# A change to a kernel

A Trainium2 kernel in raw Bass. Each change is traced through the code before it is run; then its result is given, and at the end why.

## The reference

~~~python
import numpy as np
import jax
import jax.numpy as jnp
def _softmax(x, axis=-1):
    return jax.nn.softmax(x, axis=axis)
def _gelu(x):
    return jax.nn.gelu(x, approximate=True)
def _silu(x):
    return jax.nn.silu(x)
def _sigmoid(x):
    return jax.nn.sigmoid(x)
def _layernorm(x, axis=-1, eps=1e-05):
    m = jnp.mean(x, axis=axis, keepdims=True)
    v = jnp.var(x, axis=axis, keepdims=True)
    return (x - m) / jnp.sqrt(v + eps)
def _scatter_add(tgt, idx, src, axis=0):
    return tgt.at[idx].add(src)
def _segment_sum(src, seg, n):
    return jax.ops.segment_sum(src, seg, n)
kernel_name = 'mk_adj_ffn_d1_adj_r2_ceec9e'
def setup_inputs(seed: int=0):
    np.random.seed(seed)
    _w = jnp.asarray
    def _rec_inputs():
        import jax
        import jax.numpy as jnp
        _gk = jax.random.key(seed)
        x = -0.0005207 + 1.001 * jax.random.normal(jax.random.fold_in(_gk, 1), (8192, 128), jnp.float32)
        _a = jax.random.bernoulli(jax.random.fold_in(_gk, 2), 0.00195312, (8192, 8192))
        _a = jnp.logical_or(_a, jnp.swapaxes(_a, -1, -2))
        _a = jnp.logical_or(_a, jnp.eye(8192, dtype=bool))
        _af = _a.astype(jnp.float32)
        _af = _af * jax.random.uniform(jax.random.fold_in(_gk, 3), (8192, 8192), jnp.float32, 0.05, 2.05)
        adj = _af
        return (x, adj)
    x, adj = _rec_inputs()
    def _L0_gnn_setup():
        import jax, jax.numpy as jnp
        import numpy as np
        N = 4096
        D = 128
        CUTOFF = 1.0
        MU = 1.0
        SIGMA = 0.5
        def sensitivity(r, mu, sigma):
            return jnp.exp(-(1.0 / r - 1.0 / mu) ** 2 / (2.0 * sigma * sigma))
        key = jax.random.key(seed)
        k_z, k_d, k_w = jax.random.split(key, 3)
        z = jax.random.normal(k_z, (N, D), dtype=jnp.float32)
        dist_matrix = jax.random.uniform(k_d, (N, N), dtype=jnp.float32) * 2.0 + 0.05
        W = jax.random.normal(k_w, (D, D), dtype=jnp.float32)
        B = jnp.zeros((D,), dtype=jnp.float32)
        return {'z': z, 'dist_matrix': dist_matrix, 'W': W, 'B': B}
    _L0_gnn_all = _L0_gnn_setup()
    _L0_gnn_in = {k: v for k, v in _L0_gnn_all.items() if k in ('W', 'B')}
    del _L0_gnn_all
    def _L0_ffn_setup():
        import jax, jax.numpy as jnp
        import numpy as np
        B, S, H, F, E, K = (8, 2048, 128, 256, 16, 2)
        EPS = 1e-05
        key = jax.random.key(seed)
        ks = jax.random.split(key, 9)
        sc = 0.02
        return {'x': jax.random.normal(ks[0], (B, S, H), dtype=jnp.float32), 'gate_w': jax.random.normal(ks[1], (H, E), dtype=jnp.float32) * sc, 'gate_b': jnp.zeros((E,), dtype=jnp.float32), 'w1': jax.random.normal(ks[2], (E, H, F), dtype=jnp.float32) * sc, 'b1': jnp.zeros((E, F), dtype=jnp.float32), 'w2': jax.random.normal(ks[3], (E, F, H), dtype=jnp.float32) * sc, 'b2': jnp.zeros((E, H), dtype=jnp.float32), 'gamma': jnp.ones((H,), dtype=jnp.float32), 'beta': jnp.zeros((H,), dtype=jnp.float32)}
    _L0_ffn_all = _L0_ffn_setup()
    _L0_ffn_in = {k: v for k, v in _L0_ffn_all.items() if k in ('gate_w', 'gate_b', 'w1', 'b1', 'w2', 'b2', 'gamma', 'beta')}
    del _L0_ffn_all
    return {'x': x, 'adj': adj, 'L0_gnn_W': _L0_gnn_in['W'], 'L0_gnn_B': _L0_gnn_in['B'], 'L0_ffn_gate_w': _L0_ffn_in['gate_w'], 'L0_ffn_gate_b': _L0_ffn_in['gate_b'], 'L0_ffn_w1': _L0_ffn_in['w1'], 'L0_ffn_b1': _L0_ffn_in['b1'], 'L0_ffn_w2': _L0_ffn_in['w2'], 'L0_ffn_b2': _L0_ffn_in['b2'], 'L0_ffn_gamma': _L0_ffn_in['gamma'], 'L0_ffn_beta': _L0_ffn_in['beta']}
def reference(x, adj, L0_gnn_W, L0_gnn_B, L0_ffn_gate_w, L0_ffn_gate_b, L0_ffn_w1, L0_ffn_b1, L0_ffn_w2, L0_ffn_b2, L0_ffn_gamma, L0_ffn_beta):
    import jax
    import jax.numpy as jnp
    def _L0_gnn_ref(z, dist_matrix, W, B):
        import jax, jax.numpy as jnp
        import numpy as np
        N = 4096
        D = 128
        CUTOFF = 1.0
        MU = 1.0
        SIGMA = 0.5
        def sensitivity(r, mu, sigma):
            return jnp.exp(-(1.0 / r - 1.0 / mu) ** 2 / (2.0 * sigma * sigma))
        msg = z @ W + B
        sens = sensitivity(dist_matrix, MU, SIGMA)
        weights = jnp.where(dist_matrix < CUTOFF, sens, 0.0)
        return weights @ msg
    def _L0_ffn_ref(x, gate_w, gate_b, w1, b1, w2, b2, gamma, beta):
        import jax, jax.numpy as jnp
        import numpy as np
        B, S, H, F, E, K = (8, 2048, 128, 256, 16, 2)
        EPS = 1e-05
        gate_logits = x @ gate_w + gate_b
        topk_vals, topk_idx = jax.lax.top_k(gate_logits, K)
        topk_w = jax.nn.softmax(topk_vals, axis=-1)
        h = jax.nn.relu(jnp.einsum('bsh,ehf->bsef', x, w1) + b1)
        expert_out = jnp.einsum('bsef,efh->bseh', h, w2) + b2
        sel = jnp.take_along_axis(expert_out, topk_idx[:, :, :, None], axis=2)
        moe = jnp.sum(topk_w[..., None] * sel, axis=2)
        y = x + moe
        mu = jnp.mean(y, axis=-1, keepdims=True)
        var = jnp.var(y, axis=-1, keepdims=True)
        return (y - mu) / jnp.sqrt(var + EPS) * gamma + beta
    x = x + _L0_gnn_ref(_layernorm(x, axis=-1), adj, L0_gnn_W, L0_gnn_B)
    x = x + _L0_ffn_ref(_layernorm(x, axis=-1)[None], L0_ffn_gate_w, L0_ffn_gate_b, L0_ffn_w1, L0_ffn_b1, L0_ffn_w2, L0_ffn_b2, L0_ffn_gamma, L0_ffn_beta)[0]
    return x
_drawn_inputs = setup_inputs
def setup_inputs(seed=0):
    import zlib
    import numpy as np
    out = dict(_drawn_inputs(seed))
    spreads = {'L0_gnn_B': (0.0, 0.335),
     'L0_ffn_gate_b': (0.0, 0.8),
     'L0_ffn_b1': (0.0, 2.0),
     'L0_ffn_b2': (0.0, 2.0),
     'L0_ffn_gamma': (1.0, 0.6),
     'L0_ffn_beta': (0.0, 0.8)}
    factors = {'L0_ffn_gate_w': 8.0, 'L0_ffn_w1': 8.0, 'L0_ffn_w2': 8.0}
    for name, (base, spread) in spreads.items():
        noise = np.random.default_rng([zlib.crc32(name.encode()), seed]).standard_normal(out[name].shape)
        drawn = base * np.exp(spread * noise) if base else spread * noise
        out[name] = jnp.asarray(drawn.astype(out[name].dtype))
    for name, factor in factors.items():
        out[name] = (out[name] * factor).astype(out[name].dtype)
    return out
~~~

## The kernel

This version passes the check below. Parts that the changes do not touch are left out, as marked.

~~~python
import math
import concourse.bass as bass
from concourse import mybir
from contextlib import ExitStack
F32 = mybir.dt.float32
I32 = mybir.dt.int32
U32 = mybir.dt.uint32
ALU = mybir.AluOpType
ACT = mybir.ActivationFunctionType
AX = mybir.AxisListType
P = 128
EPS = 1e-5
TINY = 1e-18
PEAK = math.exp(-2.0)
def gnn_moe_kernel(nc, x, adj, gnn_w, gnn_b, gate_w, gate_b, w1, b1, w2, b2, gamma, beta, out):
    N, D = x.shape
    E, _, F = w1.shape
    FT = F // P
    K = 2
    TB = 4
    ROWS = TB * P
    GROUPS = N // ROWS
    JC = 512
    CHUNKS = N // JC
    RING = 8
    PAIRS = JC // (2 * P)
    PPG = CHUNKS * PAIRS
    STEPS = GROUPS * PPG
    WSLOTS = 3
    TSLOTS = 3
    X_PARTS = RING // 2
    BEHIND = 2
    PARTS_OF = GROUPS // X_PARTS
    SQUARE_LEAD, LOG_LEAD, MASK_LEAD = 2, 3, 4
    assert PAIRS == 2 and CHUNKS % RING == 0 and RING % 2 == 0
    BATCHES = (8, 6, 2)
    TILES = (2, 2, 1)
    UR = [t * P for t in TILES]
    UW = max(UR)
    FIRST = [sum(BATCHES[:b]) for b in range(len(BATCHES) + 1)]
    assert FIRST[-1] == GROUPS
    REGION = [n * ROWS + u for n, u in zip(BATCHES, UR)]
    BASE = [sum(E * r + u for r, u in zip(REGION[:b], UR)) for b in range(len(BATCHES) + 1)]
    UNITS = [K * n * ROWS // u + E for n, u in zip(BATCHES, UR)]
    UNIT0 = [sum(UNITS[:b]) for b in range(len(BATCHES) + 1)]
    NU = UNIT0[-1]
    MOST = max(UNITS)
    KB = K * TB
    W1, W2, B2, B1 = 0, F, F + FT * D, F + FT * D + D
    BLOB = B1 + FT
    adj_v = adj.rearrange("(g b p) j -> p g b j", b=TB, p=P)
    out_v = out.rearrange("(g b p) d -> p g b d", b=TB, p=P)
    x_v = x.rearrange("(t p) d -> p t d", p=P)
    rows_in = nc.dram_tensor("rows_in", [BASE[-1], D], F32).ap()
    rows_out = [nc.dram_tensor(f"rows_out{b}", [n * UR[b], D], F32).ap() for b, n in enumerate(UNITS)]
    y_kept = nc.dram_tensor("y_kept", [GROUPS, P, TB * D], F32).ap()
    ctx = ExitStack()
    with ctx:
        def sb(name, shape, dt=F32):
            return ctx.enter_context(nc.sbuf_tensor(name, shape, dt))
        def sem(name):
            return ctx.enter_context(nc.semaphore(name))
        chunk = sb("chunk", [P, RING, TB, JC])
        wT = sb("wT", [P, WSLOTS, 2 * ROWS])
        msg = sb("msg", [P, N // P, D])
        xs = sb("xs", [P, N // P, D])
        blobs = sb("blobs", [P, E, BLOB])
        gws = sb("gws", [P, E])
        wgs = sb("wgs", [P, D])
        bg_bc = sb("bg_bc", [P, D])
        gb_bc = sb("gb_bc", [P, E])
        gamma_bc = sb("gamma_bc", [P, D])
        beta_bc = sb("beta_bc", [P, D])
        ident = sb("ident", [P, P])
        ones = sb("ones", [P, P])
        before = sb("before", [P, P])
        eps = sb("eps", [P, 1])
        zeros = sb("zeros", [P, UW // P * D])
        pool_carrier = sb("pool_carrier", [1, 3])
        iota_e = sb("iota_e", [P, E])
        upto_e = sb("upto_e", [P, E, E])
        region0 = sb("region0", [P, len(BATCHES), E])
        unit_steps = sb("unit_steps", [P, max(BATCHES) * TB])
        unit_no = sb("unit_no", [1, MOST])
        y = sb("y", [P, TB, D])
        yT = sb("yT", [P, ROWS])
        accT = yT
        stats = sb("stats", [P, TB, 6])
        rstd = sb("rstd", [P, N // P])
# ... lines 90 to 95 left out
        top8 = sb("top8", [P, TB, 8])
        idx8 = sb("idx8", [P, TB, 8], U32)
        idxf = sb("idxf", [P, TB, K])
        dv = sb("dv", [P, TB])
# ... lines 100 to 108 left out
        row_all = sb("row_all", [P, GROUPS, KB])
        row_back = sb("row_back", [P, GROUPS, KB], I32)
        nexts = sb("nexts", [P, E])
        ends = sb("ends", [1, len(BATCHES), E], I32)
# ... lines 113 to 122 left out
        SLOTS, RIN, RT, HT, RO, BACK, ZS, FIN = 4, 8, 3, 3, 4, 4, 3, 2
        ring = chunk[:, :, :, :].rearrange("p r b j -> p (r b j)")
        def carve(start, n, width):
            return [ring[:, start + i * width:start + (i + 1) * width] for i in range(n)]
        slots = carve(0, SLOTS, BLOB)
        RIN_AT = SLOTS * BLOB
        RT_AT = RIN_AT + RIN * UW
        HT_AT = RT_AT + RT * UW
        RO_AT = HT_AT + HT * FT * UW
        HALF = RING // 2 * TB * JC
# ... lines 133 to 136 left out
        assert RO_AT + RO * UW <= HALF
        back = [t.rearrange("p (k d) -> p k d", k=KB) for t in carve(HALF, BACK, KB * D)]
        zs = [t.rearrange("p (b d) -> p b d", b=TB) for t in carve(HALF + BACK * KB * D, ZS, ROWS)]
        fin = [t.rearrange("p (b d) -> p b d", b=TB) for t in carve(HALF + BACK * KB * D + ZS * ROWS, FIN, ROWS)]
        tp = [ctx.enter_context(nc.psum_tensor(f"tp{i}", [P, 2 * ROWS], F32)) for i in range(TSLOTS)]
        acc = ctx.enter_context(nc.psum_tensor("acc", [P, ROWS], F32))
        misc = ctx.enter_context(nc.psum_tensor("misc", [P, ROWS], F32))
        T_BANK, H_BANK, O_BANK = [tp[(STEPS - i) % TSLOTS] for i in (3, 2, 1)]
        t_bank = [T_BANK[:, i * ROWS:i * ROWS + UW] for i in range(2)]
        h_bank = [H_BANK[:, i * ROWS:i * ROWS + FT * UW] for i in range(2)]
        o_bank = [O_BANK[:, i * ROWS:i * ROWS + UW] for i in range(2)]
        loaded = [sem(f"chunk_loaded{i}") for i in range(RING)]
        gate_in = sem("gate_in")
        weights_in = sem("weights_in")
# ... lines 151 to 154 left out
        scaled = sem("scaled")
        masked = sem("masked")
        logged = sem("logged")
        inverted = sem("inverted")
        squared = sem("squared")
        turned = sem("turned")
# ... lines 161 to 195 left out
        ro_out = [sem(f"ro_out{i}") for i in range(RO)]
        back_in = [sem(f"back_in{i}") for i in range(BACK)]
        back_free = sem("back_free")
        z_in = [sem(f"z_in{i}") for i in range(ZS)]
# ... lines 200 to 202 left out
        AT_ONCE = 16
        GATE_DMAS, EXPERT_DMAS = 4, 4 + FT
        POOL_CONSTS = 7 + len(BATCHES)
        CONSTS = POOL_CONSTS + 3
        MISC = 4
        SETUP_MISC = 2
        def batch_at(i):
            return max(b for b in range(len(BATCHES)) if UNIT0[b] <= i)
        GATE_PACE = 1
        TABLE_AT, PADS_AT = 28, 47
        TAIL_TABLES = len(BATCHES) - 1
        COMBINE_WAIT, COMBINE_PACE, COMBINE_LONG = 8, 6, 10
        starts = []
        for b, n in enumerate(BATCHES):
            for _ in range(n):
                at = UNIT0[b + 1] + COMBINE_WAIT
                pace = COMBINE_PACE if starts and UR[batch_at(starts[-1])] > P else COMBINE_LONG
                starts.append(max(at, starts[-1] + pace) if starts else at)
        LAST = starts[-1] + COMBINE_LONG + 2
        def batch_of(u):
            return max(b for b in range(len(BATCHES)) if UNIT0[b] <= u)
        def row(t):
            return t.rearrange("(a d) -> a d", a=1).partition_broadcast(P)
        def rows(t, g):
            return t[:, g * TB:(g + 1) * TB, :] if len(t.shape) == 3 else t[:, g * TB:(g + 1) * TB]
        @block.sync
        def _(sp):
            def load(g, c):
                sp.dma_start(chunk[:, c % RING, :, :],
                             adj_v[:, g, :, c * JC:(c + 1) * JC]).then_inc(loaded[c % RING], 16)
            sp.dma_start(wgs[:, :], gnn_w).then_inc(x_in, 16)
            sp.dma_start(bg_bc[:, :], row(gnn_b)).then_inc(x_in, 16)
            per = N // P // X_PARTS
            for c in range(RING):
                load(0, c)
                if c % 2 == 0:
# ... lines 239 to 247 left out
            def load_gate_weights():
                for dst, src in ((gws[:, :], gate_w), (gb_bc[:, :], row(gate_b)),
                                 (gamma_bc[:, :], row(gamma)), (beta_bc[:, :], row(beta))):
                    sp.dma_start(dst, src).then_inc(gate_in, 16)
            def load_expert_part(i):
                dst, src = expert_parts[i]
                with nc.allow_non_contiguous_dma(reason="the columns of the hidden bias, once"):
                    sp.dma_start(dst, src).then_inc(weights_in, 16)
            def store_y(g):
                sp.wait_ge(ln_ready, g + 1)
                sp.dma_start(y_kept[g, :, :], y[:, :, :].rearrange("p b d -> p (b d)")).then_inc(y_stored, 16)
            region_ends, unit_rows = {}, {}
            def pad(b, e):
                if e == 0:
                    sp.wait_ge(ends_ready, b + 1)
                    sp.wait_ge(zeros_ok, 2)
                    _, values = nc.values_load_multi_w_load_instructions(
                        ends[0:1, b, :], engines=[mybir.EngineType.SP], min_val=0, max_val=BASE[-1] - UW,
                        skip_runtime_bounds_check_because="a region's start plus the rows counted in it")
                    region_ends.update(zip(range(E), values))
                sp.dma_start(rows_in[bass.ds(region_ends[e], UR[b]), :].rearrange("(p t) d -> p (t d)", t=TILES[b]),
                             zeros[:, 0:UR[b]]).then_inc(padded, 16)
            for g in range(GROUPS):
                for c in range(CHUNKS):
                    if g == GROUPS - 1 and c + RING >= CHUNKS:
                        break
                    sp.wait_ge(turned, (g * CHUNKS + c + 1) * PAIRS)
                    n = c + RING
                    load(g + n // CHUNKS, n % CHUNKS)
                    if g == 0 and c == CHUNKS // 2:
                        load_gate_weights()
                    if g == 1 and c % 2 == 0 and c // 2 < EXPERT_DMAS:
                        load_expert_part(c // 2)
                    if c == 6 and g:
                        store_y(g - 1)
                    for b in range(TAIL_TABLES):
                        if g == FIRST[b + 1] + 1 and c < E // 2:
                            pad(b, 2 * c)
                            pad(b, 2 * c + 1)
            def load_rows(u):
                b = batch_of(u)
                if u == UNIT0[b]:
# ... lines 290 to 292 left out
                    sp.wait_ge(spare_zero, len(BATCHES) * 16)
                if u == UNIT0[b] or u % AT_ONCE == 0:
                    upper = min(u // AT_ONCE * AT_ONCE + AT_ONCE, UNIT0[b + 1])
                    _, values = nc.values_load_multi_w_load_instructions(
# ... lines 297 to 301 left out
                sp.dma_start(rin[u % RIN][:, 0:UR[b]],
                             rows_in[bass.ds(unit_rows[u], UR[b]), :].rearrange("(p t) d -> p (t d)", t=TILES[b])
                             ).then_inc(rin_full[u % RIN], 16)
            def store_rows(u):
                b = batch_of(u)
                sp.wait_ge(ro_ready, u + 1)
                at = (u - UNIT0[b]) * UR[b]
                sp.dma_start(rows_out[b][at:at + UR[b], :].rearrange("(p t) d -> p (t d)", t=TILES[b]),
                             ro[u % RO][:, 0:UR[b]]).then_inc(ro_out[u % RO], 16)
            def load_z(g):
                if g == 0:
                    sp.wait_ge(y_stored, (GROUPS - 1) * 16)
                if g == GROUPS - 1:
                    sp.wait_ge(y_stored, GROUPS * 16)
                if g >= ZS:
                    sp.wait_ge(fin_ready, g - ZS + 1)
                sp.dma_start(zs[g % ZS].rearrange("p b d -> p (b d)"), y_kept[g, :, :]).then_inc(z_in[g % ZS], 16)
            def store_out(g):
                sp.wait_ge(fin_ready, g + 1)
                sp.dma_start(out_v[:, g, :, :], fin[g % FIN]).then_inc(stored[g % FIN], 16)
            sp.wait_ge(turned, (GROUPS - 1) * PPG + PPG - RING // 2 * PAIRS)
            for u in range(RIN):
                load_rows(u)
# ... lines 325 to 340 left out
                sp.wait_ge(stored[i], GROUPS // FIN * 16)
        @block.gpsimd
        def _(pool):
            pool.memset(ident[:, :], 0.0).then_inc(blank, 1)
            pool.memset(before[:, :], 1.0).then_inc(blank, 1)
            pool.memset(ones[:, :], 1.0).then_inc(const_ok, 1)
            pool.memset(eps[:, :], EPS).then_inc(const_ok, 1)
            pool.wait_ge(blank, 2)
            pool.affine_select(out=ident[:, :], in_=ident[:, :], compare_op=ALU.not_equal, fill=1.0,
                               base=0, pattern=[[-1, P]], channel_multiplier=1).then_inc(const_ok, 1)
            pool.affine_select(out=before[:, :], in_=before[:, :], compare_op=ALU.is_gt, fill=0.0,
                               base=0, pattern=[[1, P]], channel_multiplier=-1).then_inc(const_ok, 1)
            pool.memset(zeros[:, :], 0.0).then_inc(zeros_ok, 1)
            pool.memset(pool_carrier[:, :], 0.0).then_inc(zeros_ok, 1)
            pool.iota(iota_e[:, :], pattern=[[1, E]], base=0, channel_multiplier=0,
                      allow_small_or_imprecise_dtypes=True).then_inc(const_ok, 1)
            for b in range(len(BATCHES)):
                pool.iota(region0[:, b, :], pattern=[[REGION[b], E]], base=BASE[b], channel_multiplier=0,
                          allow_small_or_imprecise_dtypes=True).then_inc(const_ok, 1)
            pool.iota(unit_steps[:, :], pattern=[[P, max(BATCHES) * TB]], base=0, channel_multiplier=0,
                      allow_small_or_imprecise_dtypes=True).then_inc(const_ok, 1)
            pool.iota(unit_no[:, :], pattern=[[1, MOST]], base=0, channel_multiplier=0,
                      allow_small_or_imprecise_dtypes=True).then_inc(const_ok, 1)
            pool.wait_ge(zeros_ok, 2)
            for b in range(len(BATCHES)):
                pool.dma_start(rows_in[BASE[b + 1] - UR[b]:BASE[b + 1], :].rearrange("(p t) d -> p (t d)", t=TILES[b]),
                               zeros[:, 0:UR[b]]).then_inc(spare_zero, 16)
            def carry():
                pool.tensor_tensor(pool_carrier[0:1, 0:1], pool_carrier[0:1, 1:2], pool_carrier[0:1, 2:3],
                                   ALU.mult).then_inc(carried, 1)
            for g in range(GROUPS):
                if g:
                    pool.wait_ge(carried, g)
                pool.wait_ge(rows_ready, g + 1)
                carry()
                for k in range(K):
                    for b in range(TB):
                        pool.indirect_dma_start(
                            rows_in, bass.IndirectOffsetOnAxis(row_now[:, k, b:b + 1].bitcast(U32), 0),
                            y[:, b, :], None).then_inc(scattered, 16)
            def results_there(b):
                for i in range(RO):
                    pool.wait_ge(ro_out[i], UNIT0[b + 1] // RO * 16)
            for b, n in enumerate(BATCHES):
                for g in range(FIRST[b], FIRST[b + 1]):
                    pool.wait_ge(carried, GROUPS + g)
                    if g == FIRST[b]:
                        results_there(b)
                        pool.wait_ge(idx_ready, b + 1)
                    if g >= BACK:
                        pool.wait_ge(back_free, g - BACK + 1)
                    carry()
                    for kb in range(KB):
                        pool.indirect_dma_start(
                            back[g % BACK][:, kb, :], None, rows_out[b],
                            bass.IndirectOffsetOnAxis(row_back[:, g, kb:kb + 1].bitcast(U32), 0)).then_inc(back_in[g % BACK], 16)
        @block.scalar
        def _(act):
            act.preload_act_table_set("natural_log_exp_and_others")
            act.sem_inc(weighted, WSLOTS)
            act.wait_ge(const_ok, CONSTS)
            def slot(c):
                return chunk[:, c % RING, :, :]
            def log(g, c):
                act.wait_ge(masked, g * CHUNKS + c + 1)
                act.activation(slot(c), slot(c), ACT.Ln, bias=TINY).then_inc(logged, 1)
            def invert(g, c):
                act.wait_ge(logged, g * CHUNKS + c + 1)
                act.activation(slot(c), slot(c), ACT.Exp, scale=-1.0).then_inc(inverted, 1)
            def weigh(g, m):
                act.wait_ge(turned, g * PPG + m + 1)
                act.wait_ge(added, g * PPG + m + 1)
                act.activation(wT[:, (g * PPG + m) % WSLOTS, :], tp[(g * PPG + m) % TSLOTS][:, :], ACT.Exp, scale=-2.0).then_inc(weighted, 1)
            def guess(j, i):
                act.wait_ge(mv_ready, j + 1)
                act.activation(lnv[:, i, :], mv_now[:, i, :, 1], ACT.Ln, bias=eps[:, 0:1]).then_inc(lnv_ready, 1)
                act.wait_ge(lnv_ready, j + 1)
                act.activation(rs[:, i, :], lnv[:, i, :], ACT.Exp, scale=-0.5).then_inc(guessed, 1)
            def gate_slot(g, m):
                if m == 4:
                    guess(GROUPS + g, 0)
                if m == 16:
                    act.wait_ge(diff_ready, g + 1)
                    act.activation(ed[:, :], dv[:, :], ACT.Exp).then_inc(exp_ready, 1)
            def keep_turned(j):
                act.wait_ge(misc_full, j * SETUP_MISC + 1)
                act.activation(yT[:, :], misc[:, :], ACT.Copy).then_inc(misc_read, 1)
            log(0, 0)
            guess(0, 0)
            keep_turned(0)
            invert(0, 0)
            guess(1, 1)
            log(0, 1)
            invert(0, 1)
            keep_turned(1)
            log(0, 2)
            guess(2, 0)
            invert(0, 2)
            for g in range(GROUPS):
                for m in range(PPG):
                    c, k = divmod(m, PAIRS)
                    weigh(g, m)
                    if g == 0 and k == 1 and c + 2 < GROUPS:
                        keep_turned(c + 2)
                    n = c + LOG_LEAD
                    if not (g == GROUPS - 1 and n >= CHUNKS):
                        (log if k == 0 else invert)(g + n // CHUNKS, n % CHUNKS)
                    if g:
                        gate_slot(g - 1, m - BEHIND)
                    elif k == 0 and c + 3 < GROUPS:
                        guess(c + 3, (c + 3) % 2)
            def copy_rows(u):
                act.wait_ge(rin_turned, u + 1)
                if u >= RT:
                    act.wait_ge(hid_full, u - RT + 1)
                n = UR[batch_of(u)]
                act.activation(rT[u % RT][:, 0:n], t_bank[u % 2][:, 0:n], ACT.Copy).then_inc(rT_ready, 1)
            def relu_hidden(u):
                act.wait_ge(hid_full, u + 1)
                if u >= HT:
                    act.wait_ge(o_full, u - HT + 1)
                n = UR[batch_of(u)]
                for t in range(FT):
                    ins = act.activation(hT[u % HT][:, t * n:(t + 1) * n], h_bank[u % 2][:, t * n:(t + 1) * n],
                                         ACT.Relu, bias=slots[u % SLOTS][:, B1 + t:B1 + t + 1])
                ins.then_inc(hT_ready, 1)
            def combine_slot(g, m):
                i = g % 2
                if m == 4:
                    guess(2 * GROUPS + g, i)
                if m == 7:
                    act.wait_ge(rs_ready, g + 1)
                    for b in range(TB):
                        ins = act.activation(zs[g % ZS][:, b, :], zs[g % ZS][:, b, :], ACT.Identity,
                                             bias=shift[:, i, b:b + 1], scale=rs[:, i, b:b + 1])
                    ins.then_inc(zn_ready, 1)
            copy_rows(0)
            copy_rows(1)
            relu_hidden(0)
            for i in range(LAST):
                if i + 2 < NU:
                    copy_rows(i + 2)
                if i + 1 < NU:
                    relu_hidden(i + 1)
                if i % GATE_PACE == 0:
                    gate_slot(GROUPS - 1, i // GATE_PACE)
                for g in range(GROUPS):
                    combine_slot(g, i - starts[g])
        @block.vector
        def _(dve):
            steps = [0]
            def done(ins):
                steps[0] += 1
                ins.then_inc(vec, 1)
            def need():
                dve.wait_ge(vec, steps[0])
            def link(ins):
                done(ins)
                need()
            def slot(c):
                return chunk[:, c % RING, :, :]
            def mask(g, c):
                dve.wait_ge(loaded[c % RING], (g * (CHUNKS // RING) + c // RING + 1) * 16)
                dve.scalar_tensor_tensor(out=slot(c), in0=slot(c), scalar=1.0, in1=slot(c),
                                         op0=ALU.is_lt, op1=ALU.mult).then_inc(masked, 1)
            def square(g, c):
                dve.wait_ge(inverted, g * CHUNKS + c + 1)
                dve.scalar_tensor_tensor(out=slot(c), in0=slot(c), scalar=2.0, in1=slot(c),
                                         op0=ALU.subtract, op1=ALU.mult).then_inc(squared, 1)
            def row_stats(src):
                for b in range(TB):
                    ins = dve.bn_stats(stats[:, b, :], src[:, b, :])
                done(ins)
            def row_moments(i):
                need()
                for b in range(TB):
                    ins = dve.bn_aggr(mv_now[:, i, b, :], stats[:, b, :])
                ins.then_inc(mv_ready, 1)
            def refine(j, i, to):
                dve.wait_ge(guessed, j + 1)
                need()
                link(dve.scalar_tensor_tensor(out=nt[:, :], in0=mv_now[:, i, :, 1], scalar=EPS, in1=rs[:, i, :],
                                              op0=ALU.add, op1=ALU.mult))
                link(dve.tensor_tensor(nt[:, :], nt[:, :], rs[:, i, :], ALU.mult))
                link(dve.tensor_scalar(nt[:, :], nt[:, :], -0.5, 1.5, ALU.mult, ALU.add))
                done(dve.tensor_tensor(to, rs[:, i, :], nt[:, :], ALU.mult))
            dve.sem_inc(misc_read, 1)
# ... lines 528 to 536 left out
            dve.scalar_tensor_tensor(out=wgs[:, :], in0=misc[:, 0:D], scalar=-1.0 / D, in1=wgs[:, :],
                                     op0=ALU.mult, op1=ALU.add).then_inc(centred, 1)
            def norm_stats(j):
                dve.wait_ge(x_part[j // PARTS_OF], 16)
                if j:
                    dve.wait_ge(mv_ready, j)
                row_stats(rows(xs, j))
                row_moments(j % 2)
            def norm_rows(j):
                refine(j, j % 2, rows(rstd, j))
            def keep_messages(j):
                dve.wait_ge(misc_full, j * SETUP_MISC + 2)
                need()
                for b in range(TB):
                    ins = dve.scalar_tensor_tensor(out=rows(msg, j)[:, b, :], in0=misc[:, b * D:(b + 1) * D],
                                                   scalar=rows(rstd, j)[:, b:b + 1], in1=bg_bc[:, :],
                                                   op0=ALU.mult, op1=ALU.add)
                ins.then_inc(misc_read, 1)
            def message_slot(m):
                c, k = divmod(m, PAIRS)
                if k == 0 and c + 3 < GROUPS:
                    norm_stats(c + 3)
                if k == 1 and c + 2 < GROUPS:
                    norm_rows(c + 2)
                    keep_messages(c + 2)
            mask(0, 0)
            norm_stats(0)
            norm_stats(1)
            norm_rows(0)
            mask(0, 1)
            norm_rows(1)
            square(0, 0)
            keep_messages(0)
            mask(0, 2)
            norm_stats(2)
            square(0, 1)
            keep_messages(1)
            mask(0, 3)
            def gate_sum(g):
                dve.wait_ge(added, (g + 1) * PPG + WSLOTS)
                dve.tensor_copy(accT[:, :], acc[:, :]).then_inc(accT_out, 1)
            def gate_slot(g, m):
                results = SETUP_MISC * GROUPS + g * MISC
                if m == 2:
                    dve.wait_ge(misc_full, results + 1)
                    dve.tensor_tensor(rows(xs, g), misc[:, :].rearrange("p (b d) -> p b d", b=TB),
                                      rows(xs, g), ALU.add).then_inc(misc_read, 1)
                if m == 3:
                    dve.wait_ge(misc_read, 1 + results + 1)
# ... lines 586 to 599 left out
                if m == 9:
                    dve.wait_ge(ln_ready, g + 1)
                    dve.tensor_tensor(rows(xs, g), rows(xs, g), beta_bc[:, :].unsqueeze(1).to_broadcast([P, TB, D]),
                                      ALU.add)
                if m == 11:
                    dve.wait_ge(misc_full, results + 3)
                    dve.tensor_tensor(logits[:, :, :], misc[:, 0:TB * E].rearrange("p (b e) -> p b e", b=TB),
                                      gb_bc[:, :].unsqueeze(1).to_broadcast([P, TB, E]), ALU.add).then_inc(misc_read, 1)
                if m == 12:
                    dve.wait_ge(misc_read, 1 + results + 3)
# ... lines 610 to 627 left out
                if m == 16:
                    need()
                    dve.tensor_tensor(both[:, 0:TB, :], hot[:, 0, :, :], hot[:, 1, :, :], ALU.add).then_inc(hot_ready, 1)
                    link(dve.tensor_tensor(above[:, 1, :], hot[:, 0, 0, :], hot[:, 1, 0, :], ALU.add))
                    dve.wait_ge(hot_ready, 2 * g + 1)
                    for b in range(1, TB):
                        ins = dve.tensor_tensor(above[:, b + 1, :], above[:, b, :], both[:, b, :], ALU.add)
                        if b < TB - 1:
                            link(ins)
                    ins.then_inc(hot_ready, 1)
                if m == 19:
                    dve.wait_ge(misc_full, results + 4)
                    done(dve.tensor_tensor(rank[:, :, :], misc[:, 0:TB * E].rearrange("p (b e) -> p b e", b=TB),
                                           nexts[:, :].unsqueeze(1).to_broadcast([P, TB, E]), ALU.add))
                if m == 20:
                    need()
                    dve.tensor_tensor(nexts[:, :], misc[:, TB * E:(TB + 1) * E], nexts[:, :], ALU.add).then_inc(misc_read, 1)
                    done(dve.tensor_tensor(picked[:, :, :, :], hot[:, :, :, :],
                                           rank[:, :, :].unsqueeze(1).to_broadcast([P, K, TB, E]), ALU.mult))
# ... lines 647 to 653 left out
                if m == 23:
                    dve.wait_ge(exp_ready, g + 1)
                    done(dve.tensor_scalar(dv[:, :], ed[:, :], 1.0, None, ALU.add))
                if m == 24:
                    need()
# ... lines 659 to 665 left out
            def table_slot(b, m):
# ... lines 667 to 694 left out
                many = work[0:1, 0:UNITS[b] * E].rearrange("p (t e) -> p t e", e=E)
                u_e, u_s = unit_e[:, 0:UNITS[b]], unit_s[:, 0:UNITS[b]]
                now = slice(UNIT0[b], UNIT0[b + 1])
                if m == 5:
                    need()
                    done(dve.tensor_tensor(many, units_to[0:1, :].unsqueeze(1).to_broadcast([1, UNITS[b], E]),
                                           unit_no[:, 0:UNITS[b]].unsqueeze(2).to_broadcast([1, UNITS[b], E]), ALU.is_le))
                if m == 6:
                    need()
                    done(dve.reduce_sum(u_e, many, AX.X))
                if m == 7:
                    need()
                    done(dve.tensor_tensor(many, many, units_of[0:1, :].unsqueeze(1).to_broadcast([1, UNITS[b], E]), ALU.mult))
                if m == 8:
                    need()
                    done(dve.reduce_sum(u_s, many, AX.X))
                if m == 9:
                    need()
                    dve.tensor_scalar(e_tab[:, now], u_e, float(E - 1), None, ALU.min).then_inc(table_ready, 1)
                    done(dve.tensor_tensor(u_s, unit_no[:, 0:UNITS[b]], u_s, ALU.subtract))
                if m == 10:
                    need()
                    done(dve.tensor_scalar(u_e, u_e, float(REGION[b]), float(BASE[b]), ALU.mult, ALU.add))
                if m == 11:
                    need()
                    done(dve.scalar_tensor_tensor(out=u_s, in0=u_s, scalar=float(UR[b]), in1=u_e, op0=ALU.mult, op1=ALU.add))
                if m == 12:
                    need()
                    dve.tensor_scalar(r_tab[:, now], u_s, float(BASE[b + 1] - UR[b]), None, ALU.min).then_inc(table_ready, 1)
                    done(dve.tensor_scalar(moves[:, :], units_of[:, :], float(UR[b]), -float(REGION[b]), ALU.mult, ALU.add))
                wide = [P, n * KB, E - 1]
                moved = work[:, 0:n * KB * (E - 1)].rearrange("p (r e) -> p r e", e=E - 1)
                flat = row_all[:, FIRST[b]:FIRST[b + 1], :].rearrange("p g k -> p (g k)")
                if m == 13:
                    need()
                    done(dve.tensor_tensor(moved, flat.unsqueeze(2).to_broadcast(wide),
                                           first[:, 1:E].unsqueeze(1).to_broadcast(wide), ALU.is_ge))
                if m == 14:
                    need()
                    done(dve.tensor_tensor(moved, moved, moves[:, 0:E - 1].unsqueeze(1).to_broadcast(wide), ALU.mult))
                if m == 15:
                    need()
                    done(dve.reduce_sum(move[:, 0:n * KB], moved, AX.X))
                if m == 16:
                    need()
                    dve.scalar_tensor_tensor(out=row_back[:, FIRST[b]:FIRST[b + 1], :].rearrange("p g k -> p (g k)"),
                                             in0=flat, scalar=-float(BASE[b]), in1=move[:, 0:n * KB],
                                             op0=ALU.add, op1=ALU.add).then_inc(idx_ready, 1)
            for g in range(GROUPS):
                if g == 1:
                    dve.wait_ge(gate_in, GATE_DMAS * 16)
                    dve.tensor_tensor(upto_e[:, :, :], iota_e[:, :].unsqueeze(2).to_broadcast([P, E, E]),
                                      iota_e[:, :].unsqueeze(1).to_broadcast([P, E, E]), ALU.is_ge)
                    done(dve.tensor_copy(nexts[:, :], region0[:, 0, :]))
                for m in range(PPG):
                    if g and m == BEHIND:
                        gate_sum(g - 1)
                    c, k = divmod(m, PAIRS)
                    n = c + (MASK_LEAD if k == 0 else SQUARE_LEAD)
                    if not (g == GROUPS - 1 and n >= CHUNKS):
                        (mask if k == 0 else square)(g + n // CHUNKS, n % CHUNKS)
                    if g == 0:
                        message_slot(m)
                    else:
                        gate_slot(g - 1, m - BEHIND)
                    for b in range(TAIL_TABLES):
                        if g == FIRST[b + 1] + 1:
                            table_slot(b, m)
            experts = {}
            def fetch(u):
                b = batch_of(u)
                if u == 0:
                    dve.wait_ge(weights_in, EXPERT_DMAS * 16)
                if u == UNIT0[b]:
                    dve.wait_ge(table_ready, 2 * b + 2)
                if u == UNIT0[b] or u % AT_ONCE == 0:
                    upper = min(u // AT_ONCE * AT_ONCE + AT_ONCE, UNIT0[b + 1])
                    _, values = nc.values_load_multi_w_load_instructions(
                        e_tab[0:1, u:upper], engines=[mybir.EngineType.DVE], min_val=0, max_val=E - 1,
                        skip_runtime_bounds_check_because="a count of experts, clamped to the last one")
                    experts.update(zip(range(u, upper), values))
                if u >= SLOTS:
                    dve.wait_ge(ro_ready, u - SLOTS + 1)
                dve.tensor_copy(slots[u % SLOTS], blobs[:, bass.ds(experts[u], 1), :].rearrange("p a f -> p (a f)")).then_inc(slot_full, 1)
            def add_bias(u):
                dve.wait_ge(o_full, u + 1)
                if u >= RO:
                    dve.wait_ge(ro_out[u % RO], u // RO * 16)
                n, t = UR[batch_of(u)], TILES[batch_of(u)]
                dve.tensor_tensor(ro[u % RO][:, 0:n].rearrange("p (t d) -> p t d", t=t),
                                  o_bank[u % 2][:, 0:n].rearrange("p (t d) -> p t d", t=t),
                                  slots[u % SLOTS][:, B2:B2 + D].unsqueeze(1).to_broadcast([P, t, D]),
                                  ALU.add).then_inc(ro_ready, 1)
            def combine_slot(g, m):
                i, z = g % 2, zs[g % ZS]
                if m == 0:
                    dve.wait_ge(z_in[g % ZS], (g // ZS + 1) * 16)
                    dve.wait_ge(back_in[g % BACK], (g // BACK + 1) * KB * 16)
                if m in (0, 1):
                    if m == 1:
                        need()
                    for b in range(TB):
                        ins = dve.scalar_tensor_tensor(out=z[:, b, :], in0=back[g % BACK][:, m * TB + b, :],
                                                       scalar=rows(share, g)[:, b, m:m + 1], in1=z[:, b, :],
                                                       op0=ALU.mult, op1=ALU.add)
                    done(ins)
                if m == 2:
                    need()
                    dve.sem_inc(back_free, 1)
                    row_stats(z)
                if m == 3:
                    row_moments(i)
                if m == 5:
                    refine(2 * GROUPS + g, i, rs[:, i, :])
# ... lines 809 to 815 left out
                if m == 9:
                    need()
                    if g >= FIN:
                        dve.wait_ge(stored[g % FIN], g // FIN * 16)
                    dve.tensor_tensor(fin[g % FIN], z, rows(xs, g), ALU.add).then_inc(fin_ready, 1)
            dve.wait_ge(turned, (GROUPS - 1) * PPG + PPG - RING // 2 * PAIRS)
            for u in range(2):
                fetch(u)
# ... lines 824 to 835 left out
        def _(pe):
# ... lines 837 to 840 left out
            def turn_rows(src):
                for b in range(TB):
                    ins = pe.transpose(misc[:, b * P:(b + 1) * P], src[:, b, :], ident[:, :])
                ins.then_inc(misc_full, 1)
            def message_turn(j):
                pe.wait_ge(misc_read, 1 + j * SETUP_MISC)
                pe.wait_ge(x_part[j // PARTS_OF], 16)
                turn_rows(rows(xs, j))
            def message_products(j):
                pe.wait_ge(misc_read, 1 + j * SETUP_MISC + 1)
                for b in range(TB):
                    ins = pe.matmul(misc[:, b * D:(b + 1) * D], yT[:, b * P:(b + 1) * P], wgs[:, :],
                                    start=True, stop=True)
                ins.then_inc(misc_full, 1)
# ... lines 855 to 858 left out
            def gate_slot(g, m):
                results = 1 + SETUP_MISC * GROUPS + g * MISC
                if m == 1:
                    pe.wait_ge(accT_out, g + 1)
                    pe.wait_ge(misc_read, results)
                    for b in range(TB):
                        ins = pe.transpose(misc[:, b * P:(b + 1) * P], accT[:, b * P:(b + 1) * P], ident[:, :])
                    ins.then_inc(misc_full, 1)
                if m == 7:
                    pe.wait_ge(ln_ready, g + 1)
                    turn_rows(y)
                if m == 10:
                    pe.wait_ge(misc_read, results + 2)
                    for b in range(TB):
                        ins = pe.matmul(misc[:, b * E:(b + 1) * E], yT[:, b * P:(b + 1) * P], gws[:, :],
                                        start=True, stop=True)
                    ins.then_inc(misc_full, 1)
                if m == 17:
                    pe.wait_ge(hot_ready, 2 * (g + 1))
                    ranks = misc[:, 0:(TB + 1) * E]
                    pe.matmul(ranks, before[:, :], both[:, :, :].rearrange("p b e -> p (b e)"), start=True, stop=False)
                    pe.matmul(ranks, ones[:, :], above[:, :, :].rearrange("p b e -> p (b e)"), start=False,
                              stop=True).then_inc(misc_full, 1)
            def products(g, m):
                pe.wait_ge(weighted, WSLOTS + g * PPG + m + 1)
                if g and m == 0:
                    pe.wait_ge(accT_out, g)
                if g == 0 and m % PAIRS == 0:
                    pe.wait_ge(misc_read, 1 + (m // PAIRS + 1) * SETUP_MISC)
                for k in range(2):
                    n = 2 * m + k
                    ins = pe.matmul(acc[:, :], msg[:, n, :], wT[:, (g * PPG + m) % WSLOTS, k * ROWS:(k + 1) * ROWS],
                                    start=(n == 0), stop=(n == 2 * PPG - 1))
                ins.then_inc(added, 1)
            for g in range(GROUPS):
                if g == 1:
                    pe.wait_ge(gate_in, GATE_DMAS * 16)
                for m in range(PPG):
                    c, k = divmod(m, PAIRS)
                    s = g * PPG + m
                    if k == 0:
                        pe.wait_ge(squared, g * CHUNKS + c + 1)
                    if s >= TSLOTS:
                        pe.wait_ge(weighted, WSLOTS + s + 1 - TSLOTS)
                    for t in range(2):
                        for b in range(TB):
                            j = (2 * k + t) * P
                            ins = pe.transpose(tp[s % TSLOTS][:, t * ROWS + b * P:t * ROWS + (b + 1) * P],
                                               chunk[:, c % RING, b, j:j + P], ident[:, :])
                    ins.then_inc(turned, 1)
                    if s >= BEHIND:
                        products(*divmod(s - BEHIND, PPG))
                    if g == 0 and c + 2 < GROUPS:
                        (message_turn if k == 0 else message_products)(c + 2)
                    if g:
                        gate_slot(g - 1, m - BEHIND)
            for m in range(PPG - BEHIND, PPG):
                products(GROUPS - 1, m)
            def turn_tile(u):
                pe.wait_ge(rin_full[u % RIN], (u // RIN + 1) * 16)
                if u >= 2:
                    pe.wait_ge(rT_ready, u - 1)
                for t in range(TILES[batch_of(u)]):
                    ins = pe.transpose(t_bank[u % 2][:, t * P:(t + 1) * P], rin[u % RIN][:, t * D:(t + 1) * D], ident[:, :])
                ins.then_inc(rin_turned, 1)
            def hidden(u):
                pe.wait_ge(slot_full, u + 1)
                pe.wait_ge(rT_ready, u + 1)
                if u >= 2:
                    pe.wait_ge(hT_ready, u - 1)
                n = UR[batch_of(u)]
                for t in range(FT):
                    ins = pe.matmul(h_bank[u % 2][:, t * n:(t + 1) * n],
                                    slots[u % SLOTS][:, W1 + t * P:W1 + (t + 1) * P], rT[u % RT][:, 0:n],
                                    start=True, stop=True)
                ins.then_inc(hid_full, 1)
            def output(u):
                pe.wait_ge(hT_ready, u + 1)
                if u >= 2:
                    pe.wait_ge(ro_ready, u - 1)
                n = UR[batch_of(u)]
                for r in range(0, n, P):
                    for t in range(FT):
                        ins = pe.matmul(o_bank[u % 2][:, r:r + D], hT[u % HT][:, t * n + r:t * n + r + P],
                                        slots[u % SLOTS][:, W2 + t * D:W2 + (t + 1) * D],
                                        start=(t == 0), stop=(t == FT - 1))
                ins.then_inc(o_full, 1)
# ... lines 946 to 956 left out
_INS = ['x', 'adj', 'L0_gnn_W', 'L0_gnn_B', 'L0_ffn_gate_w', 'L0_ffn_gate_b', 'L0_ffn_w1', 'L0_ffn_b1',
        'L0_ffn_w2', 'L0_ffn_b2', 'L0_ffn_gamma', 'L0_ffn_beta']
_OUTS = [((8192, 128), 'float32')]
def kernel(**inputs):
# ... lines 961 to 966 left out
    for name in _INS:
        a = _np.ascontiguousarray(inputs[name])
        arrays[f"in_{name}_dram"] = a
        args.append(nc.dram_tensor(f"in_{name}_dram", a.shape, _mybir.dt.from_np(a.dtype), kind="ExternalInput").ap())
    for i, (shape, dtype) in enumerate(_OUTS):
        dt = _mybir.dt.from_np(_np.dtype(dtype))
        args.append(nc.dram_tensor(f"out_{i}_dram", shape, dt, kind="ExternalOutput").ap())
    gnn_moe_kernel(nc, *args)
    r = _run(nc, [arrays], core_ids=[0])
    got = tuple(r.results[0][f"out_{i}_dram"] for i in range(len(_OUTS)))
    return got[0]
~~~

## The check

Each version is built for the chip and then run in the instruction-level simulator with its race detector on. The run must end, and the outputs must be finite and agree with the reference within bounds. A version can fail by a data race, a semaphore race, a deadlock, NaN or inf, wrong values, a read of memory that it has not written, or a refusal by the build. The simulator fills memory that was never written with NaN and refuses most reads of bytes that still belong to an earlier tile.

## Change 1, to the kernel above

~~~diff
--- before.py
+++ after.py
@@ -393,7 +393,7 @@
                     for kb in range(KB):
                         pool.indirect_dma_start(
                             back[g % BACK][:, kb, :], None, rows_out[b],
-                            bass.IndirectOffsetOnAxis(row_back[:, g, kb:kb + 1].bitcast(U32), 0)).then_inc(back_in[g % BACK], 16)
+                            bass.IndirectOffsetOnAxis(row_back[:, g, kb:kb + 1].bitcast(U32), 0), compute_op=ALU.add).then_inc(back_in[g % BACK], 16)
         @block.scalar
         def _(act):
             act.preload_act_table_set("natural_log_exp_and_others")
~~~

### Trace

1. The diff has one hunk, in `block.gpsimd`. The gather `pool.indirect_dma_start(back[g % BACK][:, kb, :], None, rows_out[b], ...)` gains `compute_op=ALU.add`. It touches `back` (4 buffers of [128, 8, 128] fp32), `rows_out`, `row_back` and `back_in`. No shape, index, wait or increment changes.

2. Is the operation legal for its queue? The Trainium skill's DMA page ties accumulation during DMA to the GpSimd software path, and this DMA is issued from `pool`. Both sides are fp32, so there is no cast, and source and destination are DRAM and SBUF, so there is no PSUM. The page names indirect accumulation. Whether the builder objects to it in a gather is not stated; no printed line shows a refusal.

3. Each destination now has to be read as well as written. Where does `back` live? `ring` is the flattened `chunk`, and `HALF = RING // 2 * TB * JC` = 4*4*512 = 8192. `carve(HALF, BACK, KB * D)` gives four pieces of 1024 elements: 8192..12287. One ring slot is 2048 elements, so these are ring slots 4 and 5. `rin`, `rT`, `hT` and `ro` stay below HALF by the printed assert. `zs` starts at 12288, so it does not overlap `back`.

4. Who wrote slots 4 and 5 last? CHUNKS = 8192/512 = 16. In the last group (g=15), chunks 12 and 13 use c % 8 = 4 and 5. Loads stop at `c + RING >= CHUNKS`, so nothing reloads them. They went through `mask`, `log`, `invert` and `square`. No printed line clears `back`, and lines 133-136 and 824-835 are left out.

5. What values remain? Most adjacency entries are zero, and `is_lt` times the entry leaves 0 for zeros and for entries >= 1. `ACT.Ln` with `bias=TINY` gives ln(1e-18) = -41.4, then `Exp, scale=-1.0` gives about 1e18. `square` computes (v - 2)*v, about 1e36. This is finite in fp32, and the weights from it, exp(-2e36), are 0, so the original is healthy. A kept entry r leaves (1/r - 2)/r, which is at least -1 and at most a few hundred.

6. Trip g=0: `carry()`, then kb = 0..7 each add `rows_out[0]` rows onto buffer 0. The result is about 1e36 + row, that is 1e36, in most elements. Trip g=3 meets the same kind of residue in buffer 3. Trip g=4 waits `back_free` >= 1 and adds onto buffer 0 as used by group 0. The last, g=15, adds onto buffer 3 with groups 3, 7 and 11 still summed in it.

7. Does the extra read open a race? The eight DMAs of a group touch disjoint `kb` columns. Before g=0, Pool waits in `results_there(0)` and on `idx_ready`. UNITS[0] = 2*8*512/256 + 16 = 48, so each `ro_out[i]` must reach 12*16 = 192. These are stores of results computed after the loops over the ring. PE reads of slots 4 and 5 and DVE's `square` precede those results. For reuse, `dve.sem_inc(back_free, 1)` stands after `need()`, so the reads have completed. `back_in` still rises by 8*16 = 128 per group. The accumulation hazard is another access in flight on the same bytes, and these waits exclude one.

8. Is the result merely wrong, or does it overflow? `combine_slot(0, 0)` and `(0, 1)` form z = z + share0*back + share1*back, about 1e36, as the shares are softmax weights. `row_stats(z)` runs `bn_stats`. A column where one of the two entries was kept misses a share of 1e36. Kept entries are about 0.2% of the matrix, and 256 entries feed one token row, so roughly a third of the rows have such a column among 128. The squared deviation there is near 1e72 times the squared share, beyond fp32's 3.4e38. The variance becomes inf.

9. What follows inf? `guess(2 * GROUPS + g, i)` takes Ln(inf) = inf, then Exp(-0.5*inf) = 0, since exp maps -inf to 0. `refine` computes (inf + EPS)*0 = NaN, and `rs` becomes NaN. ScalarE applies it as `scale=rs[...]`, so NaN reaches `zs`, then `fin` and the output. Lines 809-815 of `combine_slot` are left out, but they come after the inf already exists.

10. Weighing: the semaphores hold, and the bytes read were written, so neither hang nor unwritten read is indicated. The certain fault is accumulation onto leftover 1e36 values, met at group 0's combine. It would give wrong values in any case, but the variance overflows first, so non-finite values are the forecast. A builder refusal of the accumulating gather remains the smaller alternative.

Verdict before the run: it produces NaN or inf (chance of passing: 2 in 100).

### Result

The version produced NaN or inf.

~~~text
NonfiniteError: stats has 256 nonfinite elements, 33.33333333333333%
~~~

## Trying a fix

Steps 6 and 8 found this: the message's 256 nonfinite elements lie in `stats`, which `row_stats(z)` fills from `z`. A repair must zero each `back` buffer before every trip's accumulating gathers; Pool can do so after its existing waits, with a semaphore ordering the DMAs behind the memset.

~~~diff
--- before.py
+++ after.py
@@ -197,4 +197,5 @@
         back_in = [sem(f"back_in{i}") for i in range(BACK)]
         back_free = sem("back_free")
+        back_clear = sem("back_clear")
         z_in = [sem(f"z_in{i}") for i in range(ZS)]
         fin_ready = sem("fin_ready")
@@ -390,5 +391,7 @@
                     if g >= BACK:
                         pool.wait_ge(back_free, g - BACK + 1)
+                    pool.memset(back[g % BACK][:, :, :], 0.0).then_inc(back_clear, 1)
                     carry()
+                    pool.wait_ge(back_clear, g + 1)
                     for kb in range(KB):
                         pool.indirect_dma_start(
~~~

Each gather now adds its row to zero, so `back` holds what the plain copy gave, on reused buffers too. The memset follows `results_there`, `idx_ready` and `back_free`, which already guarded the DMA's writes, and `back_clear` reaches g + 1 in trip g, so no wait is unmet. One more semaphore is needed. The remaining risk is a race report over the ring's old bytes or over the accumulate's read, which the first failure could have hidden. Chance of passing: 88 in 100.

The patched version passed the check.

The run confirms the cure: with `back` zeroed behind `back_free` and before each trip's gathers, sums equal the plain rows, and the race report that the forecast feared did not appear. The gathers still accumulate, so the change is kept. The patch adds one order: Pool waits for each trip's memset before it issues the gathers. The patched version was not run on a chip. The printed code shows no second place to mend.

## Why change 1 failed

The rule comes from the Trainium skill's DMA page: an accumulating DMA reads its destination and writes it later. Before the change, each plain gather overwrote its whole `kb` column, so the residue, which comes from the code, was never read. Uniform residue likely overflows too: one fp32 rounding step at 1e36 is about 8e28, whose square passes 3.4e38. A chip would be harmed too, since the code leaves the same large values in SBUF.

The trace in hindsight. The decisive work was steps 4 to 6: the last writers of slots 4 and 5, and a residue of 1e36.

Step 8 is incomplete. It rests the overflow on rows with a kept entry, "roughly a third of the rows". That share recounts to about 0.38, but the message's count fits two bad values in all 128 partitions, likely the squared-deviation terms.

Step 9 goes past the point where the check stopped, `stats`, and passes over left-out lines; its NaN was not reached. Step 4 also noted left-out lines.

The result settles step 2's doubt about a build refusal. Step 7's reading of the waits holds: the patched version keeps the accumulating gathers and passes with the race detector on. The wrong values named in step 10 have the same source and are absent from the patched version.

To carry over. When a gather or other DMA is changed from overwrite to accumulate, find who last wrote each destination byte before the first add and on each reuse of the buffer. Carry that residue through whatever next reads the buffer; even a small one gives wrong sums.
